# A change to a kernel

A Trainium2 kernel in raw Bass. Each change is traced through the code before it is run; then its result is given, and at the end why.

## The inputs

From the reference program:

~~~python
kernel_name = 'mk_prb_d1_jaxref_r4_92c536'
~~~

The reference program's inputs, by name, type and shape:

~~~text
L0_attn_x: float32 [4, 1024, 256]
L0_attn_W_qkv: float32 [256, 768]
L0_attn_b_qkv: float32 [768]
L0_attn_W_out: float32 [256, 256]
L0_attn_b_out: float32 [256]
L0_ffn_w_gate: float32 [16, 256]
L0_ffn_w1_e: float32 [16, 128, 256]
L0_ffn_w3_e: float32 [16, 128, 256]
L0_ffn_w2_e: float32 [16, 256, 128]
L0_ffn_w1_s: float32 [256, 256]
L0_ffn_w3_s: float32 [256, 256]
L0_ffn_w2_s: float32 [256, 256]
~~~

## The kernel

This version passes the check below. Parts that the changes do not touch are left out, as marked.

~~~python
from contextlib import ExitStack
import numpy as np
import concourse.bass as bass
# ... lines 4 to 9 stand in the diff
AX = mybir.AxisListType
P = 128
B, T, C = 4, 1024, 256
N = B * T
H, D = 16, 16
NT = N // P
TPB = T // P
CC = C // P
E, F = 16, 128
NS = 2
G, TOPG, TOPK = 4, 2, 4
# ... lines 21 to 23 left out
HG = 4
NG = B * H // HG
# ... lines 26 to 36 stand in the diff
        return
    eng.wait_ge(sem, n)
def wait_alone(eng, sem, n, passed):
    eng.wait_ge(sem, n)
    eng.sem_inc(passed, 1)
class Chain:
    def __init__(self, eng, sem, passed=None):
        self.eng, self.sem, self.passed, self.base, self.n = eng, sem, passed, 0, 0
    def link(self, ins):
        self.n += 1
        ins.then_inc(self.sem, 1)
        self.follow(self.passed)
# ... lines 49 to 61 left out
def steps(eng, n, per, total, work):
    deepest = max(lag for lag, _ in work)
    def round_(j, count=per):
        for s in range(count):
            for lag, part in work:
                k = j * per + s - lag
                if isinstance(k, int) and not 0 <= k < total:
                    continue
                part(k, (s - lag) % per, j + (s - lag) // per)
    round_(0)
    with eng.Fori(1, n) as j:
        round_(j)
    round_(n, deepest)
def stage_a(nc, x, w_qkvg, b_qkv, rope, s_q, s_k, s_v, s_xn, keep, first):
    W = 3 * C + E
    with ExitStack() as ctx:
        sb = lambda n, s, d=F32: ctx.enter_context(nc.sbuf_tensor(n, s, d))
        ps = lambda n, s: ctx.enter_context(nc.psum_tensor(n, s, F32))
        sem = lambda n: ctx.enter_context(nc.semaphore(n))
# ... lines 81 to 88 left out
        ident = keep["ident"]
# ... lines 90 to 95 left out
        xn = sb("xn_a", [P, 4, C])
        xt = sb("xt_a", [P, 2, CC, P])
        qks = sb("qks", [P, 2, 2 * C])
# ... lines 99 to 106 stand in the diff
            ex=[P, TPB, E], sc=[P, TPB, E], hi=[P, TPB * G, 2], lo=[P, TPB * G, 2], m1=[P, TPB * G],
            m2=[P, TPB * G], gs=[P, TPB, G], gt=[P, TPB, G, G], ge=[P, TPB, G, G], lt4=[P, G, G],
            rank=[P, TPB, G], ok=[P, TPB, G], ms=[P, TPB, E], top=[P, TPB, 8], a=[P, TPB, PAD + E], bq=[P, TPB, PAD + E],
# ... lines 110 to 114 left out
        pR = [ps(f"pR{i}", [P, 512]) for i in range(2)]
        x_in = [sem(f"x_in{b}") for b in range(B)]
        w_in, c_in, b_in, b3_in = sem("w_in"), sem("c_in"), sem("b_in"), sem("b3_in")
        id_ok, ones_ok, bp_ok = sem("id_ok"), sem("ones_ok"), sem("bp_ok")
        b0_ok, brest_ok, stats_ok = sem("b0_ok"), sem("brest_ok"), sem("stats_ok")
        dve_own, pool_own = sem("dve_own_a"), sem("pool_own_a")
        var_ok, std_ok = sem("var_ok"), sem("std_ok")
# ... lines 122 to 128 stand in the diff
        lg_ok, ex_ok, ex_used = sem("lg_ok"), sem("ex_ok"), sem("ex_used")
        sel_ok, mats_ok = sem("sel_ok"), sem("mats_ok")
# ... lines 131 to 137 stand in the diff
            sp.dma_start(xs[:, 0:TPB, :], x_tiles[0]).then_inc(x_in[0], 16)
            sp.dma_start(wsb[:], w_qkvg.rearrange("(c p) n -> p c n", p=P)).then_inc(w_in, 16)
            for b in range(1, B):
                sp.dma_start(xs[:, b * TPB:(b + 1) * TPB, :], x_tiles[b]).then_inc(x_in[b], 16)
# ... lines 142 to 145 left out
            def store_xn(k, t, b):
                sp.wait_ge(xn_ok, k + 1)
                sp.dma_start(s_xn[bass.ds(k * P, P), :], xn[:, t % 4, :]).then_inc(xn_out[t % 4], 16)
            def store_v(k, t, b):
# ... lines 150 to 179 stand in the diff
        def _(pool):
            own = Chain(pool, pool_own)
            own.link(nc.gpsimd.memset(ident[:], 0.0))
            nc.gpsimd.affine_select(out=ident[:], in_=ident[:], compare_op=ALU.not_equal, fill=1.0, base=0,
                                    pattern=[[-1, P]], channel_multiplier=1).then_inc(id_ok, 1)
            nc.gpsimd.memset(ones3[:], 1.0).then_inc(ones_ok, 1)
            nc.gpsimd.memset(vst[:], 1.0).then_inc(ones_ok, 1)
            nc.gpsimd.memset(keep["ones"][:], 1.0).then_inc(mats_ok, 1)
            below = keep["below"]
            own.link(nc.gpsimd.memset(below[:], 1.0))
# ... lines 190 to 197 stand in the diff
                pool.wait_ge(qks_ok, k + 1)
                need(pool, qr_ok, k - 1)
                src = qks[:, sl, :].rearrange("p (h d) -> p h d", d=D)
                dst = rs[:, sl, :].rearrange("p (h d) -> p h d", d=D)
                sn = ropesb[:, t, 1:2, :]
                hd = D // 2
                nc.gpsimd.tensor_tensor(dst[:, :, 0:hd], src[:, :, hd:D],
                                        sn[:, :, 0:hd].to_broadcast([P, 2 * H, hd]), ALU.mult)
                nc.gpsimd.tensor_tensor(dst[:, :, hd:D], src[:, :, 0:hd],
# ... lines 207 to 218 stand in the diff
            v = nc.vector
            v.memset(brow[:, 3 * C:W], 0.0).then_inc(b0_ok, 1)
# ... lines 221 to 223 left out
            v.tensor_tensor(brest[:], brow[:], bparts[0][:], ALU.subtract).then_inc(brest_ok, 1)
            dve.wait_ge(bp_ok, 2)
            dve.wait_ge(brest_ok, 1)
            v.tensor_tensor(bparts[2][:], brest[:], bparts[1][:], ALU.subtract).then_inc(bp_ok, 1)
            def spread(t0, t1):
# ... lines 229 to 231 left out
                v.tensor_scalar(var[:, t0:t1], mv[:, t0:t1, 1], EPS, None, ALU.add).then_inc(var_ok, 1)
# ... lines 233 to 255 left out
            def other_stats(k, t, b):
# ... lines 257 to 264 left out
                if t == 6:
# ... lines 266 to 270 left out
                    v.tensor_scalar(var[:, TPB:NT], mv[:, TPB:NT, 1], EPS, None, ALU.add).then_inc(var_ok, 1)
# ... lines 272 to 274 left out
            def normalise(k, t, b):
# ... lines 276 to 278 left out
                v.tensor_scalar(xn[:, t % 4, :], pick(xs[:, bass.ds(k, 1), :]),
                                pick(mv[:, bass.ds(k, 1), 0:1]), rstd[:, bass.ds(k, 1)],
                                ALU.subtract, ALU.mult).then_inc(xn_ok, 1)
            def rotate(k, t, b):
                dve.wait_ge(rc_ok, k + 1)
                dve.wait_ge(rs_ok, k + 1)
                need(dve, qrT_ok, k - 1)
# ... lines 286 to 296 stand in the diff
                for piece in {3: (0, 1), 4: (2, 3), 5: (4, 5), 6: (6,), 7: (7,)}.get(t, ()):
                    route(nc, dve, own, gb, keep, b, piece, ex_ok, ex_used, sel_ok, passed_dve)
                assert t != TPB - 1 or own.n == ROUTE_LINKS, own.n
            steps(dve, B, TPB, NT, [(0, normalise), (0, other_stats), (BACK, rest), (ROT, rotate), (TPB, routing)])
            own.base, own.n = setup + ROOT_LINKS + B * ROUTE_LINKS, 0
            dve.wait_ge(sel_ok, B)
            own.link(v.tensor_reduce(keep["cntf"][:], keep["sel"][:].rearrange("p n e -> p e n"), AX.X, ALU.add))
            v.tensor_copy(keep["cnt"][:], keep["cntf"][:])
        @block.scalar
        def _(act):
            act.wait_ge(b_in, 16)
            act.wait_ge(b0_ok, 1)
            nc.scalar.activation(bparts[0][:], brow[:], ACT.Copy).then_inc(bp_ok, 1)
# ... lines 310 to 314 left out
            def root(k, t, b):
# ... lines 316 to 318 left out
            def turn(k, t, b):
# ... lines 320 to 323 left out
            def take(k, t, b):
                act.wait_ge(qk_ok, k + 1)
                need(act, qr_ok, k - 1)
                nc.scalar.activation(qks[:, t % 2, :], pQ[t % 2][:, :], ACT.Copy).then_inc(qks_ok, 1)
# ... lines 328 to 334 left out
                if t == TPB - 1:
                    act.wait_ge(lg_ok, k + 1)
                    need(act, ex_used, b)
                    nc.scalar.activation(gb["ex"][:], lg[:, bass.ds(b * TPB, TPB), :], ACT.Exp, scale=-1.0)\
                        .then_inc(ex_ok, 1)
# ... lines 340 to 355 stand in the diff
            pe.wait_ge(ones_ok, 1)
            pe.wait_ge(w_in, 16)
            pe.wait_ge(b3_in, 48)
            def turn(k, t, b):
                pe.wait_ge(xn_ok, k + 1)
                need(pe, xt_ok, k - 1)
                for c in range(CC):
                    mm = pe.transpose(pT[t % 2][:, c * P:(c + 1) * P], xn[:, t % 4, c * P:(c + 1) * P], ident[:])
                mm.then_inc(xT_ok, 1)
            def project(k, t, b):
# ... lines 366 to 368 left out
                for c in range(CC):
                    mm = pe.matmul(pQ[t % 2][:, :], xt[:, t % 2, c, :], wsb[:, c, 0:2 * C],
                                   start=False, stop=(c == CC - 1))
                mm.then_inc(qk_ok, 1)
                need(pe, lg_ok, k - 1)
                pe.matmul(pV[t % 2][:, 0:C + E], ones3[:], bias3[:, 2 * C:W], start=True, stop=False)
                for c in range(CC):
                    mm = pe.matmul(pV[t % 2][:, 0:C + E], xt[:, t % 2, c, :], wsb[:, c, 2 * C:W],
                                   start=False, stop=(c == CC - 1))
# ... lines 378 to 390 stand in the diff
    tt = lambda o, x, y, op: own.link(v.tensor_tensor(o, x, y, op))
    bc = lambda a, shape: a.to_broadcast(shape)
    hi, lo, gs = gb["hi"], gb["lo"], gb["gs"]
    rows = bass.ds(b * TPB, TPB)
# ... lines 395 to 430 left out
        own.link(v.tensor_reduce(gb["cnt"][:], gb["a"][:, :, PAD:], AX.X, ALU.add))
        own.link(v.tensor_scalar(gb["cnt"][:], gb["cnt"][:], -1.0, float(TOPK), ALU.mult, ALU.add))
# ... lines 433 to 437 left out
        v.tensor_copy(keep["sel"][:, rows, :], gb["a"][:, :, PAD:]).then_inc(sel_ok, 1)
# ... lines 439 to 453 left out
def running_count(v, own, gb, name):
    for sh, src, dst in ((1, name, "c"), (2, "c", "ex2"), (4, "ex2", "c"), (8, "c", "ms")):
        to = gb[dst][:] if dst == "ms" else gb[dst][:, :, PAD:]
# ... lines 457 to 466 stand in the diff
        own.link(nc.gpsimd.tensor_tensor(a[..., 0:width], a[..., 0:width], a[..., width:2 * width], ALU.add))
def plan_counters(nc, own, plan, s_idx, zero_out, counters_ok):
# ... lines 469 to 477 left out
def plan_counts(nc, own, plan, keep, counters_ok, nt_ok):
    full = [P, E, NT]
    own.eng.wait_ge(counters_ok, 1)
# ... lines 481 to 483 left out
def plan_offsets(nc, own, plan, nt_ok, sums_ok):
    g = nc.gpsimd
    wait_alone(own.eng, nt_ok, 1, own.passed)
    for sh, src, dst in ((1, "nt", "c0"), (2, "c0", "c1"), (4, "c1", "c0"), (8, "c0", "c1")):
# ... lines 488 to 491 left out
    own.eng.sem_inc(sums_ok, 1)
def plan_places(nc, own, plan, keep):
    g = nc.gpsimd
    shape = [P, NT, TOPK, E]
# ... lines 496 to 501 left out
def plan_tiles(nc, own, plan, sums_ok, eid_ok):
    shape = [P, 2, E]
    own.eng.wait_ge(sums_ok, 1)
    own.link(nc.vector.tensor_tensor(plan["le"][:], plan["c1"][:].unsqueeze(1).to_broadcast(shape),
# ... lines 506 to 524 stand in the diff
def stage_b(nc, s_q, s_k, s_v, s_o, s_idx, w13, w2, w_out, b_out, keep, first):
# ... lines 526 to 548 stand in the diff
        st_ok, exp_ok, pv_ok = sem("st_ok"), sem("exp_ok"), sem("pv_ok")
        mx_full, mx_free = sem("mx_full"), sem("mx_free")
        mp_ok = sem("mp_ok")
        mrow_in = [sem(f"mrow_in{i}") for i in range(2)]
        osb_ok, rec_ok = sem("osb_ok"), sem("rec_ok")
        o_out = [sem(f"o_out{i}") for i in range(2)]
        pool_own, passed = sem("pool_own_b"), sem("passed_b")
# ... lines 556 to 571 left out
        FIRST = AHEAD + 1
        FIRST_ROWS = 18
        before = [sum(len(uses(i)) for i in range(k)) for k in range(QUADS + 1)]
        PER = before[QUADS]
        def place(g, k, i):
            return FIRST + g * PER + before[k] + i
        @block.sync
        def _(sp):
            def load(buf, gi):
                load_operands(sp, s_q, s_k, qt[buf], kt[buf], gi, qk_in[buf])
            def load_v(buf, j, gg):
# ... lines 583 to 589 stand in the diff
                sp.dma_start(dst.rearrange("(n p) c -> p n c", p=P),
                             on[:, half, :, :, :].rearrange("p n h d -> p n (h d)")).then_inc(o_out[half], 16)
# ... lines 592 to 611 left out
            def weights(g):
                w_in = keep["w_in"]
                if g == 0:
# ... lines 615 to 618 left out
                    sp.dma_start(keep["w13"][:], w13.rearrange("(c p) e n -> p c e n", p=P)).then_inc(w_in, 16)
                    return
                sp.dma_start(keep["w2"][:], w2).then_inc(w_in, 16)
                sp.dma_start(keep["w_out"][:], w_out.rearrange("(c p) n -> p c n", p=P)).then_inc(w_in, 16)
# ... lines 623 to 626 left out
                sp.wait_ge(plan_out[i], 64 * NT // 2)
            sp.dma_start(keep["idf"][:], s_idx.rearrange("(q a p) o -> a q (p o)", q=2, p=P)).then_inc(keep["idf_in"], 16)
# ... lines 629 to 656 stand in the diff
                nc.gpsimd.tensor_copy(plan["slot"][:, sl, :], keep["where"][:, bass.ds(n * TOPK, TOPK)])\
                    .then_inc(slot_ok, 1)
                nc.gpsimd.tensor_copy(plan["data"][:, sl:sl + 1], plan["tok"][:, bass.ds(n, 1)]).then_inc(slot_ok, 1)
                wait_alone(pool, slot_ok, 2 * (n + 1), passed)
                for k in range(TOPK):
                    pool.indirect_dma_start(
                        out=s_idx, out_offset=bass.IndirectOffsetOnAxis(ap=plan["slot"][:, sl, k:k + 1], axis=0),
                        in_=plan["data"][:, sl:sl + 1], in_offset=None).then_inc(plan_out[sl], 16)
            split(0, 0, 15)
            plan_offsets(nc, planned, plan, nt_ok, sums_ok)
            def body(j):
                for gg in range(2):
                    g = j * 2 + gg
                    for half in (1, 0):
# ... lines 671 to 677 left out
                        elif i == 1:
                            wait_alone(pool, zero_out, 16, passed)
# ... lines 680 to 683 left out
            for i in range(2):
                wait_alone(pool, plan_out[i], 64 * NT // 2, passed)
        @block.scalar
        def _(act):
            def body(j):
                for gg in range(2):
                    g = j * 2 + gg
                    for k in range(QUADS):
                        q = g * QUADS + k
# ... lines 693 to 726 stand in the diff
                nc.vector.reciprocal(rec[:].unsqueeze(2), o[:, :, D:VW]).then_inc(rec_ok, 1)
                dve.wait_ge(rec_ok, u + 1)
                need(dve, o_out[half], outs * 16)
                nc.vector.tensor_tensor(on[:, half, :, :, :].rearrange("p n h d -> p (n h) d"), o[:, :, 0:D],
                                        rec[:].unsqueeze(2).to_broadcast([P, 16, D]), ALU.mult).then_inc(mx_free, 1)
            planned = Chain(dve, plan_dve)
            for use in range(FIRST):
                n = use - (use > FIRST_ROWS)
                if use == FIRST_ROWS - 3:
                    dve.wait_ge(keep_ok, 1)
                    plan_counts(nc, planned, plan, keep, counters_ok, nt_ok)
# ... lines 738 to 744 stand in the diff
                    for k in range(QUADS):
                        if k in (SWITCH, SWITCH + 8):
                            need(dve, mp_ok, 2 * g + 1 + k // 8)
                        if isinstance(j, int) and gg == 0 and k == 3:
                            plan_tiles(nc, planned, plan, sums_ok, eid_ok)
                        for i, what in enumerate(uses(k)):
                            use = place(g, k, i)
                            slot = (FIRST + before[k] + i) % 2
                            if what == "out":
                                u = 2 * g + k // 8 - 1
                                half = (k // 8 + 1) % 2
                                if isinstance(u, int) and u < 0:
                                    dve.wait_ge(mx_full, use + 1)
                                    nc.vector.memset(rec[:], 1.0).then_inc(mx_free, 1)
                                    continue
                                normalise(use, slot, half, u, g - (1 if half else 0))
                            elif what == "rows":
# ... lines 762 to 768 stand in the diff
        def _(pe):
            def scores_max(buf, task, slot, use):
# ... lines 771 to 814 stand in the diff
                                   sel[:, n:n + 1, :].to_broadcast([P, NT - 1 - n, E]),
                                   start=False, stop=True, skip_group_check=True)
                    if n == NT - 2:
                        mm.then_inc(pre_ok, 1)
            for use in range(FIRST):
                for n in range(2 * use - 1, 2 * use + 1):
                    count_ahead(n)
                if use == FIRST_ROWS:
# ... lines 823 to 866 stand in the diff
                                turn_rows(slots[2], place(g, k, 2), 1 if k == ROWS1 else 0,
                                          2 * g + (1 if k == ROWS1 else 2))
            rounds(pe, NG // 2, body)
            pv(1, QUADS - 1, NG * QUADS - 1, 2 * NG - 1)
            end = FIRST + NG * PER
            turn_out(end % 2, end, 2 * NG - 1)
BUF_D, EARLY = 8, 4
def load_token_tile(eng, x, s_xn, s_o, keep, k, buf):
    rows = bass.ds(k * P, P)
    done = keep["in_ok"][buf]
    eng.dma_start(keep["xr"][:, buf, :], x.rearrange("b t c -> (b t) c")[rows, :]).then_inc(done, 16)
    eng.dma_start(keep["xo"][:, buf, 0, :], s_xn[rows, :]).then_inc(done, 16)
    eng.dma_start(keep["xo"][:, buf, 1, :], s_o[rows, :]).then_inc(done, 16)
def stage_c(nc, x, s_xn, s_o, s_idx, s_y, keep):
    PER, HALF = 8, 4
    with ExitStack() as ctx:
        sb = lambda n, s, d=F32: ctx.enter_context(nc.sbuf_tensor(n, s, d))
        sem = lambda n: ctx.enter_context(nc.semaphore(n))
        w13, w2, eid = keep["w13"], keep["w2"], keep["eid"]
        idf, idf_in = keep["idf"], keep["idf_in"]
        idx = sb("idx", [P, NX], U32)
        slot = sb("slot_c", [P, 2, HALF], U32)
# ... lines 889 to 894 left out
        ident = keep["ident"]
        pT, pG, pH, pY = ([ctx.enter_context(nc.psum_tensor(f"c_{n}{i}", [P, 512], F32)) for i in range(2)]
# ... lines 897 to 902 left out
        passed = sem("passed_c")
# ... lines 904 to 966 left out
        def _(pe):
# ... lines 968 to 979 left out
            def turn(k, t, j):
# ... lines 981 to 1004 left out
def stage_d(nc, x, s_xn, s_o, s_y, out, keep):
    PER, HALF, BUF = 8, 4, BUF_D
    used = lambda t, j, n: j * PER // n + t // n
    with ExitStack() as ctx:
        sb = lambda n, s, d=F32: ctx.enter_context(nc.sbuf_tensor(n, s, d))
        sem = lambda n: ctx.enter_context(nc.semaphore(n))
        w13, w2, wo, bo = keep["w13"], keep["w2"], keep["w_out"], keep["b_out"]
        xr, xo, in_ok = keep["xr"], keep["xo"], keep["in_ok"]
        xot = sb("xot", [P, BUF, 4, P])
        slot = sb("slot_d", [P, 2, HALF * TOPK], U32)
# ... lines 1015 to 1020 left out
        ident = keep["ident"]
        pT, pG, pH, pA = ([ctx.enter_context(nc.psum_tensor(f"d_{n}{i}", [P, 512], F32)) for i in range(2)]
# ... lines 1023 to 1028 left out
        dve_own, passed = sem("dve_own_d"), sem("passed_d")
# ... lines 1030 to 1047 left out
        def _(pool):
            def gather(k, t, j):
# ... lines 1050 to 1056 left out
                for n in range(TOPK):
                    place = (t % HALF) * TOPK + n
# ... lines 1059 to 1112 left out
        def _(pe):
            def turn(k, t, j):
                pe.wait_ge(in_ok[t % BUF], 48 * (used(t, j, BUF) + 1))
                need(pe, xt_ok, k - 1)
                for n in range(4):
                    mm = pe.transpose(pT[t % 2][:, n * P:(n + 1) * P],
                                      xo[:, t % BUF, n // 2, (n % 2) * P:(n % 2 + 1) * P], ident[:])
                mm.then_inc(xT_ok, 1)
            def up(k, t, j):
                pe.wait_ge(xt_ok, k + 1)
                need(pe, hb_ok, k - 1)
                for c in range(CC):
                    mm = pe.matmul(pG[t % 2][:, :], xot[:, t % BUF, c, :],
# ... lines 1126 to 1128 left out
            def turn_h(k, t, j):
                pe.wait_ge(hb_ok, k + 1)
                need(pe, ht_ok, k - 1)
                for n in range(NS):
                    mm = pe.transpose(pH[t % 2][:, n * P:(n + 1) * P], hb[:, t % 2, n, :], ident[:])
                mm.then_inc(hT_ok, 1)
            def down(k, t, j):
# ... lines 1136 to 1139 left out
                for n in range(NS):
                    mm = pe.matmul(pA[t % 2][:, 0:C], ht[:, t % 2, n, :], w2[:, E + n, :], start=False,
                                   stop=(n == NS - 1))
# ... lines 1143 to 1150 stand in the diff
    s_idx = nc.dram_tensor("s_idx", [NX * P, 1], F32).ap()
    s_y = nc.dram_tensor("s_y", [NX * P, C], F32).ap()
    with ExitStack() as ctx:
        sb = lambda n, shape, d=F32: ctx.enter_context(nc.sbuf_tensor(n, shape, d))
        keep = dict(
            sel=sb("sel", [P, NT, E], BF16),
            mk=sb("mk", [P, NT, TOPK, E]),
            wk=sb("wk", [P, NT, TOPK]),
            pre=sb("pre", [P, NT, E]),
            tot=sb("tot", [P, E]),
            cntf=sb("cntf", [P, E]), cnt=sb("cnt", [P, E], BF16),
            ones=sb("ones", [P, P], BF16), below=sb("below", [P, P], BF16),
            where=sb("where", [P, NT * TOPK], U32),
# ... lines 1164 to 1177 stand in the diff
        stage_d(nc, x, s_xn, s_o, s_y, out, keep)
def rope_table():
    inv = (1.0 / ROPE_BASE ** (np.arange(0, D, 2, dtype=np.float32) / np.float32(D))).astype(np.float32)
# ... lines 1181 to 1206 left out
~~~

## The check

Each version is built for the chip and then run in the instruction-level simulator with its race detector on. The run must end, and the outputs must be finite and agree with the reference within bounds. A version can fail by a data race, a semaphore race, a deadlock, NaN or inf, wrong values, a read of memory that it has not written, or a refusal by the build. The simulator fills memory that was never written with NaN and refuses most reads of bytes that still belong to an earlier tile.

## Change 1, to the kernel above

~~~diff
--- before.py
+++ after.py
@@ -4,6 +4,7 @@
 from concourse import mybir
 F32 = mybir.dt.float32
 BF16 = mybir.dt.bfloat16
+F32R = mybir.dt.float32r
 I32, U32 = mybir.dt.int32, mybir.dt.uint32
 ALU = mybir.AluOpType
 ACT = mybir.ActivationFunctionType
@@ -26,11 +27,13 @@
 GR = HG * D
 QH = T // 2
 VW = D + 1
-Q_PART = [0, 0, 0, 1, 1, 2]
-K_PART = [0, 1, 2, 0, 1, 0]
+PARTS = 2
+Q_PART = [0, 0, 1]
+K_PART = [0, 1, 0]
 TERMS = len(Q_PART)
 KR = TERMS * D
-MR = 3
+MR = PARTS
+LANE = 64
 SCALE = D ** -0.5
 def need(eng, sem, n):
     if isinstance(n, int) and n <= 0:
@@ -99,8 +102,7 @@
         rc = sb("rc", [P, 2, 2 * C])
         rs = sb("rs", [P, 2, 2 * C])
         qr = sb("qr", [P, 2, 2 * C])
-        r1 = sb("r1", [P, 2, 4, P])
-        stg = sb("stg", [P, 2, 3, 4, 4 * P], BF16)
+        stg = sb("stg", [P, 2, PARTS, 4, 4 * P], F32R)
         vst = sb("vst", [P, 2, H, VW])
         lg = sb("lg", [P, NT, E])
         gb = {n: sb("g_" + n, sh) for n, sh in dict(
@@ -122,7 +124,7 @@
         xn_ok, xT_ok, xt_ok = sem("xn_ok"), sem("xT_ok"), sem("xt_ok")
         qk_ok, qks_ok, vg_ok, vs_ok = sem("qk_ok"), sem("qks_ok"), sem("vg_ok"), sem("vs_ok")
         rc_ok, rs_ok, qr_ok, qrT_ok = sem("rc_ok"), sem("rs_ok"), sem("qr_ok"), sem("qrT_ok")
-        p1_ok, r1_ok, p2_ok, p3_ok = sem("p1_ok"), sem("r1_ok"), sem("p2_ok"), sem("p3_ok")
+        p1_ok, p2_ok = sem("p1_ok"), sem("p2_ok")
         st_out = [sem(f"st_out{i}") for i in range(2)]
         v_out = [sem(f"v_out{i}") for i in range(2)]
         xn_out = [sem(f"xn_out{i}") for i in range(4)]
@@ -131,7 +133,7 @@
         passed, passed_dve = sem("passed_a"), sem("passed_dve_a")
         block = ctx.enter_context(nc.Block())
         x_tiles = x.rearrange("b (n p) c -> b p n c", p=P)
-        TURN, PROJ, ROT, BACK, SPLIT = 2, 3, 4, 6, 7
+        TURN, PROJ, ROT, BACK = 2, 3, 4, 6
         @block.sync
         def _(sp):
             sp.dma_start(brow[:, 0:3 * C], b_qkv.rearrange("(a c) -> a c", a=1)).then_inc(b_in, 16)
@@ -150,30 +152,30 @@
                 sp.wait_ge(vs_ok, k + 1)
                 sp.dma_start(s_v[bass.ds(k * P, P), :, :], vst[:, t % 2, :, :]).then_inc(v_out[t % 2], 16)
             def store_parts(k, t, b):
-                if isinstance(k, int) and k == NT - SPLIT + 1:
+                if isinstance(k, int) and k == NT - BACK + 1:
                     for i in range(2):
-                        sp.wait_ge(st_out[i], 12 * 16 * (B - 1))
-                    load_operands(sp, s_q, s_k, first["qt"], first["kt"], 0, first["qk_in"])
+                        sp.wait_ge(st_out[i], STORES * 16 * (B - 1))
+                    load_operands(sp, s_q, s_k, first["qt"], first["kt"][0], 0, first["qk_in"])
                 if t % 4 != 3:
                     return
                 hh = t // 4
-                sp.wait_ge(p3_ok, k + 1)
+                sp.wait_ge(p1_ok, k + 1)
                 sp.wait_ge(p2_ok, k + 1)
-                for part in range(3):
+                for part in range(PARTS):
                     for blk in range(4):
                         heads = slice((blk % 2) * H // 2, (blk % 2 + 1) * H // 2)
                         if blk < 2:
                             dst = s_q[hh, bass.ds(b, 1), part, :, heads, :]
                         else:
                             dst = s_k[bass.ds(b, 1), part, :, heads, hh * QH:(hh + 1) * QH]
-                        sp.dma_start(dst.rearrange("b d h t -> (b h) d t"), stg[:, hh, part, blk, :])\
+                        sp.dma_start(dst.rearrange("b d h t -> (b h) d t"), stg[:, hh, part, blk, :].bitcast(F32))\
                             .then_inc(st_out[hh], 16)
-            steps(sp, B, TPB, NT, [(0, store_xn), (PROJ, store_v), (SPLIT, store_parts)])
+            steps(sp, B, TPB, NT, [(0, store_xn), (PROJ, store_v), (BACK, store_parts)])
             for i in range(2):
                 sp.wait_ge(v_out[i], 16 * NT // 2)
             load_values(sp, s_v, first["vt"], 0, 0, first["v_in"])
             for i in range(2):
-                sp.wait_ge(st_out[i], 12 * 16 * B)
+                sp.wait_ge(st_out[i], STORES * 16 * B)
                 sp.wait_ge(xn_out[2 * i], 16 * NT // 4)
                 sp.wait_ge(xn_out[2 * i + 1], 16 * NT // 4)
         @block.gpsimd
@@ -190,8 +192,11 @@
             nc.gpsimd.affine_select(out=below[:], in_=below[:], compare_op=ALU.is_gt, fill=0.0, base=0,
                                     pattern=[[1, P]], channel_multiplier=-1).then_inc(mats_ok, 1)
             pool.wait_ge(mats_ok, 2)
-            nc.gpsimd.memset(first["kt"][KR:KR + MR, :, :], 1.0).then_inc(mats_ok, 1)
-            pool.wait_ge(mats_ok, 3)
+            for buf in range(2):
+                for par in range(2):
+                    rows = slice(par * LANE + LANE // 2, (par + 1) * LANE)
+                    nc.gpsimd.memset(first["kt"][buf][rows, :, :].bitcast(F32), -1.0).then_inc(mats_ok, 1)
+            pool.wait_ge(mats_ok, 6)
             pool.wait_ge(c_in, 16)
             def sines(k, t, b):
                 sl = t % 2
@@ -207,12 +212,7 @@
                                         sn[:, :, hd:D].to_broadcast([P, 2 * H, hd]), ALU.mult).then_inc(rs_ok, 1)
                 nc.gpsimd.tensor_tensor(rc[:, sl, :].rearrange("p (h d) -> p h d", d=D), src,
                                         ropesb[:, t, 0:1, :].to_broadcast([P, 2 * H, D]), ALU.mult).then_inc(rc_ok, 1)
-            def part3(k, t, b):
-                sl, hh, c0 = t % 2, t // 4, (t % 4) * P
-                pool.wait_ge(p2_ok, k + 1)
-                nc.gpsimd.tensor_tensor(stg[:, hh, 2, :, c0:c0 + P], r1[:, sl, :, :],
-                                        stg[:, hh, 1, :, c0:c0 + P], ALU.subtract).then_inc(p3_ok, 1)
-            steps(pool, B, TPB, NT, [(SPLIT, part3), (PROJ, sines)])
+            steps(pool, B, TPB, NT, [(PROJ, sines)])
         @block.vector
         def _(dve):
             own = Chain(dve, dve_own)
@@ -286,11 +286,9 @@
                 v.tensor_tensor(qr[:, t % 2, :], rc[:, t % 2, :], rs[:, t % 2, :], ALU.add).then_inc(qr_ok, 1)
             def rest(k, t, b):
                 dve.wait_ge(p1_ok, k + 1)
-                need(dve, p3_ok, k - 1)
-                need(dve, p2_ok, k - 1)
                 c0 = (t % 4) * P
-                v.tensor_tensor(r1[:, t % 2, :, :], pR[t % 2][:, :].rearrange("p (k n) -> p k n", k=4),
-                                stg[:, t // 4, 0, :, c0:c0 + P], ALU.subtract).then_inc(r1_ok, 1)
+                v.tensor_tensor(stg[:, t // 4, 1, :, c0:c0 + P], pR[t % 2][:, :].rearrange("p (k n) -> p k n", k=4),
+                                stg[:, t // 4, 0, :, c0:c0 + P].bitcast(F32), ALU.subtract).then_inc(p2_ok, 1)
             def routing(k, t, b):
                 if t == 3:
                     own.base, own.n = setup + ROOT_LINKS + b * ROUTE_LINKS, 0
@@ -340,16 +338,12 @@
             def part1(k, t, b):
                 act.wait_ge(qrT_ok, k + 1)
                 if t % 4 == 0:
-                    need(act, st_out[t // 4], b * 12 * 16)
+                    need(act, st_out[t // 4], b * STORES * 16)
                 c0 = (t % 4) * P
                 nc.scalar.activation(stg[:, t // 4, 0, :, c0:c0 + P],
                                      pR[t % 2][:, :].rearrange("p (k n) -> p k n", k=4), ACT.Copy)\
                     .then_inc(p1_ok, 1)
-            def part2(k, t, b):
-                act.wait_ge(r1_ok, k + 1)
-                c0 = (t % 4) * P
-                nc.scalar.activation(stg[:, t // 4, 1, :, c0:c0 + P], r1[:, t % 2, :, :], ACT.Copy).then_inc(p2_ok, 1)
-            steps(act, B, TPB, NT, [(0, root), (BACK, part1), (TURN, turn), (SPLIT, part2), (PROJ, take)])
+            steps(act, B, TPB, NT, [(0, root), (BACK, part1), (TURN, turn), (PROJ, take)])
         @block.tensor
         def _(pe):
             pe.wait_ge(id_ok, 1)
@@ -378,13 +372,14 @@
                 mm.then_inc(vg_ok, 1)
             def back(k, t, b):
                 pe.wait_ge(qr_ok, k + 1)
-                need(pe, r1_ok, k - 1)
+                need(pe, p2_ok, k - 1)
                 for blk in range(4):
                     mm = pe.transpose(pR[t % 2][:, blk * P:(blk + 1) * P], qr[:, t % 2, blk * P:(blk + 1) * P],
                                       ident[:])
                 mm.then_inc(qrT_ok, 1)
             steps(pe, B, TPB, NT, [(BACK, back), (TURN, turn), (PROJ, project)])
 ROOT_LINKS, ROUTE_LINKS = 5, 42
+STORES = 4 * PARTS
 PAD = 8
 def route(nc, dve, own, gb, keep, b, piece, ex_ok, ex_used, sel_ok, passed):
     v = nc.vector
@@ -457,10 +452,18 @@
         own.link(v.tensor_tensor(to, gb[src][:, :, PAD:], gb[src][:, :, PAD - sh:PAD - sh + E], ALU.add))
 QUADS = 16
 KC = T // P
-LOAD = 16 * 9
+LOAD = 16 * 12
 AHEAD = 20
 SWITCH = (32 - AHEAD) // 2
 ROWS1, ROWS0 = SWITCH, SWITCH + 8
+ORDER = [2, 3, 0, 1]
+RING = [[0, 1, 2, 0], [1, 2, 0, 1]]
+def place_of(task):
+    half, pair, qi, par = task // 16, task % 16 // 8, task % 8 // 2, task % 2
+    return half, par, pair, qi
+def column(task):
+    half, par, pair, qi = place_of(task)
+    return par * 8 + pair * 4 + qi
 def halve(nc, own, a, width):
     while width > 1:
         width //= 2
@@ -506,19 +509,20 @@
                                      plan["tile"][:].unsqueeze(2).to_broadcast(shape), ALU.is_le))
     own.link(nc.vector.tensor_reduce(plan["eidf"][:], plan["le"][:], AX.X, ALU.add))
     nc.vector.tensor_scalar(plan["eidc"][:], plan["eidf"][:], float(E - 1), None, ALU.min).then_inc(eid_ok, 1)
-Q_RUNS = [(0, 1, 3), (1, 1, 2), (2, 1, 1)]
-K_RUNS = [(0, 3, 1), (0, 2, 1), (0, 1, 1)]
+Q_RUNS = [(0, 1, 2), (1, 1, 1)]
+K_RUNS = [(0, 2, 1), (0, 1, 1)]
 def load_operands(eng, s_q, s_k, qt, kt, gi, done):
     for src, dst, runs in ((s_q[0], qt[:, 0, :, :], Q_RUNS), (s_q[1], qt[:, 1, :, :], Q_RUNS), (s_k, kt, K_RUNS)):
-        row = 0
-        for part, count, rep in runs:
-            heads = bass.ds(gi % 4 * HG, HG)
-            parts = src[bass.ds(gi // 4, 1), part:part + count, :, heads, :].rearrange("b a d h t -> (b a) d (h t)")
-            if rep > 1:
-                parts = parts.to_broadcast([rep, D, parts.shape[2]])
-            end = row + count * rep * D
-            eng.dma_start(dst[row:end], parts).then_inc(done, 16)
-            row = end
+        for par in range(2):
+            row = par * LANE
+            for part, count, rep in runs:
+                heads = bass.ds(gi % 4 * HG + par * HG // 2, HG // 2)
+                parts = src[bass.ds(gi // 4, 1), part:part + count, :, heads, :].rearrange("b a d h t -> (b a) d (h t)")
+                if rep > 1:
+                    parts = parts.to_broadcast([rep, D, parts.shape[2]])
+                end = row + count * rep * D
+                eng.dma_start(dst[row:end].bitcast(F32), parts).then_inc(done, 16)
+                row = end
 def load_values(eng, s_v, vt, j, gg, done):
     eng.dma_start(vt[:, :, :], s_v[bass.ds((j // 2) * T, T), bass.ds((j % 2) * 2 * HG + gg * HG, HG), :]
                   .rearrange("(n p) h w -> p n (h w)", p=P)).then_inc(done, 16)
@@ -526,23 +530,20 @@
     with ExitStack() as ctx:
         sb = lambda n, s, d=F32: ctx.enter_context(nc.sbuf_tensor(n, s, d))
         sem = lambda n: ctx.enter_context(nc.semaphore(n))
-        qt = [first["qt"], sb("qt1", [P, 2, HG, QH], BF16)]
-        kt = [first["kt"], sb("kt1", [P, HG, T], BF16)]
+        qt = [first["qt"], sb("qt1", [P, 2, HG // 2, QH], F32R)]
+        kt = first["kt"]
         vt = [first["vt"], sb("vt1", [P, KC, HG * VW])]
         pr = sb("pr", [P, 8, QH])
         mx = sb("mx", [P, 2, 16])
-        mrest = sb("mrest", [P, 16])
-        mp = sb("mp", [P, 2, 3, 16], BF16)
-        mrow = sb("mrow", [48, 2, P], BF16)
+        mp = sb("mp", [P, 2, 2, PARTS, 8], F32R)
+        mrow = sb("mrow", [16 * PARTS, 2, P], F32R)
         osb = sb("osb", [P, QH])
         rec = sb("rec", [P, 16])
         on = sb("on", [P, 2, 4, HG, D])
-        identb = sb("identb", [P, P], BF16)
         ident = keep["ident"]
         pm = [ctx.enter_context(nc.psum_tensor(f"pm{i}", [P, 2, 512], F32)) for i in range(2)]
-        pst = [ctx.enter_context(nc.psum_tensor(f"pst{i}", [P, 512], F32)) for i in range(2)]
-        po = [ctx.enter_context(nc.psum_tensor(f"po{i}", [P, 512], F32)) for i in range(2)]
-        id_ok, row1_ok, po_ok = sem("idb_ok"), sem("row1_ok"), sem("po_ok")
+        pst = [ctx.enter_context(nc.psum_tensor(f"pst{i}", [P, 512], F32)) for i in range(3)]
+        po = ctx.enter_context(nc.psum_tensor("po", [P, 512], F32))
         qk_in = [first["qk_in"], sem("qk_in1")]
         v_in = [first["v_in"], sem("v_in1")]
         pre_ok, keep_ok = sem("pre_ok"), sem("keep_ok")
@@ -583,7 +584,10 @@
                 load_values(sp, s_v, vt[buf], j, gg, v_in[buf])
             def rows(use, half, buf):
                 sp.wait_ge(mx_free, use + 1)
-                sp.dma_start(qt[buf][KR:KR + MR, half, :, :], mrow[:, half, :]).then_inc(mrow_in[half], 16)
+                for par in range(2):
+                    at, n = par * LANE + KR, 8 * PARTS
+                    sp.dma_start(qt[buf][at:at + MR, half, :, :].bitcast(F32),
+                                 mrow[par * n:(par + 1) * n, half, :].bitcast(F32)).then_inc(mrow_in[half], 16)
             def store(use, half, j, gg):
                 sp.wait_ge(mx_free, use + 1)
                 dst = s_o[bass.ds((j // 2) * T + half * QH, QH), bass.ds((j % 2) * 2 * GR + gg * GR, GR)]
@@ -629,28 +633,20 @@
             store(FIRST + NG * PER, 1, NG // 2 - 1, 1)
             for i in range(2):
                 sp.wait_ge(o_out[i], 16 * NG)
-            sp.wait_ge(mrow_in[0], 16 * (NG + 1))
+            sp.wait_ge(mrow_in[0], 32 * (NG + 1))
             sp.wait_ge(eid_in, 32)
         @block.gpsimd
         def _(pool):
             own = Chain(pool, pool_own, passed)
-            own.link(nc.gpsimd.memset(identb[:], 0.0))
-            nc.gpsimd.affine_select(out=identb[:], in_=identb[:], compare_op=ALU.not_equal, fill=1.0, base=0,
-                                    pattern=[[-1, P]], channel_multiplier=1).then_inc(id_ok, 1)
-            wait_alone(pool, id_ok, 1, passed)
-            nc.gpsimd.memset(kt[1][KR:KR + MR, :, :], 1.0).then_inc(row1_ok, 1)
-            wait_alone(pool, row1_ok, 1, passed)
-            start = own.n
             planned = Chain(pool, plan_own, passed)
             plan_counters(nc, planned, plan, s_idx, zero_out, counters_ok)
             def split(n, half, last_use):
-                own.base, own.n = start + n * 4, 0
+                own.base, own.n = n, 0
                 wait_alone(pool, mx_free, last_use + 1, passed)
-                own.link(nc.gpsimd.tensor_scalar(mp[:, half, 0, :], mx[:, half, :], -1.0, 0.0, ALU.mult, ALU.add))
-                own.link(nc.gpsimd.tensor_tensor(mrest[:], mx[:, half, :], mp[:, half, 0, :], ALU.add))
-                own.link(nc.gpsimd.tensor_scalar(mp[:, half, 1, :], mrest[:], -1.0, 0.0, ALU.mult, ALU.add))
-                own.link(nc.gpsimd.tensor_tensor(mrest[:], mrest[:], mp[:, half, 1, :], ALU.add))
-                nc.gpsimd.tensor_scalar(mp[:, half, 2, :], mrest[:], -1.0, 0.0, ALU.mult, ALU.add).then_inc(mp_ok, 1)
+                whole = mx[:, half, :].rearrange("p (u c) -> p u c", u=2)
+                own.link(nc.gpsimd.tensor_copy(mp[:, half, :, 0, :], whole))
+                nc.gpsimd.tensor_tensor(mp[:, half, :, 1, :], whole, mp[:, half, :, 0, :].bitcast(F32), ALU.subtract)\
+                    .then_inc(mp_ok, 1)
             def send(n, sl, uses):
                 if not (isinstance(uses, int) and uses == 0):
                     wait_alone(pool, plan_out[sl], 64 * uses, passed)
@@ -693,34 +689,33 @@
                         need(act, pv_ok, q - 1)
                         for i in range(4):
                             act.wait_ge(st_ok, q * 4 + i + 1)
-                            nc.scalar.activation(pr[:, (k % 2) * 4 + i, :], pst[i % 2][:, :], ACT.Exp, scale=SCALE)\
-                                .then_inc(exp_ok, 1)
-                            if k % 8 == 1 and i == 1:
+                            nc.scalar.activation(pr[:, (k % 2) * 4 + ORDER[i], :], pst[RING[k % 2][i]][:, :], ACT.Exp,
+                                                 scale=SCALE).then_inc(exp_ok, 1)
+                            if k % 8 == 0 and i == 1:
                                 u = 2 * g + k // 8 - 1
                                 if not (isinstance(u, int) and u < 0):
-                                    take_o(u, (k // 8 + 1) % 2)
-            def take_o(u, half):
+                                    take_o(u)
+            def take_o(u):
                 act.wait_ge(pv_ok, 8 * (u + 1))
-                nc.scalar.activation(osb[:, :], po[half][:, :], ACT.Copy).then_inc(osb_ok, 1)
+                nc.scalar.activation(osb[:, :], po[:, :], ACT.Copy).then_inc(osb_ok, 1)
             act.wait_ge(pre_ok, 1)
-            nc.scalar.activation(keep["tot"][:], pst[1][:, 0:E], ACT.Copy).then_inc(keep_ok, 1)
+            nc.scalar.activation(keep["tot"][:], pst[2][:, 0:E], ACT.Copy).then_inc(keep_ok, 1)
             act.wait_ge(pre_ok, 2)
-            nc.scalar.activation(keep["pre"][:].rearrange("p n e -> p (n e)"), po[1][:, :], ACT.Copy)\
+            nc.scalar.activation(keep["pre"][:].rearrange("p n e -> p (n e)"), po[:, :], ACT.Copy)\
                 .then_inc(keep_ok, 1)
-            act.wait_ge(po_ok, 1)
             rounds(act, NG // 2, body)
-            take_o(2 * NG - 1, 1)
+            take_o(2 * NG - 1)
         @block.vector
         def _(dve):
-            nc.vector.memset(po[0][:, :], 0.0).then_inc(po_ok, 1)
-            def maximum(use, slot, half, col):
+            def maximum(use, slot, task):
+                half, col = task // 16, column(task)
                 dve.wait_ge(mx_full, use + 1)
                 nc.vector.tensor_reduce(mx[:, half, col:col + 1], pm[slot][:, :, :].rearrange("p a n -> p (a n)"),
                                         AX.X, ALU.max).then_inc(mx_free, 1)
             def maxrows(use, slot, half, sent):
                 dve.wait_ge(mx_full, use + 1)
-                need(dve, mrow_in[half], 16 * sent)
-                nc.vector.tensor_copy(mrow[:, half, :], pm[slot][0:48, 0, 0:P]).then_inc(mx_free, 1)
+                need(dve, mrow_in[half], 32 * sent)
+                nc.vector.tensor_copy(mrow[:, half, :], pm[slot][0:16 * PARTS, 0, 0:P]).then_inc(mx_free, 1)
             def normalise(use, slot, half, u, outs):
                 dve.wait_ge(mx_full, use + 1)
                 o = pm[slot][:, 0, :].rearrange("p (m w) -> p m w", w=32)
@@ -738,7 +733,7 @@
                 if use == FIRST_ROWS:
                     maxrows(use, use % 2, 0, 0)
                 else:
-                    maximum(use, use % 2, n // 16, n % 16)
+                    maximum(use, use % 2, n)
             def body(j):
                 for gg in range(2):
                     g = j * 2 + gg
@@ -762,7 +757,7 @@
                                 half = 1 if k == ROWS1 else 0
                                 maxrows(use, slot, half, g if half else g + 1)
                             else:
-                                maximum(use, slot, what // 16, what % 16)
+                                maximum(use, slot, what)
             rounds(dve, NG // 2, body)
             normalise(FIRST + NG * PER, (FIRST + NG * PER) % 2, 1, 2 * NG - 1, NG - 1)
         @block.tensor
@@ -771,44 +766,47 @@
                 for kk in range(2):
                     max_half(buf, task, slot, use, kk)
             def max_half(buf, task, slot, use, kk):
-                half, h, qi = task // 16, task % 16 // 4, task % 4
+                half, par, pair, qi = place_of(task)
                 if kk == 0:
                     need(pe, mx_free, use - 1)
-                mm = pe.matmul(pm[slot][:, kk, :], qt[buf][0:KR, half, h, qi * P:(qi + 1) * P],
-                               kt[buf][0:KR, h, kk * 512:(kk + 1) * 512], start=True, stop=True)
+                rows = slice(par * LANE, par * LANE + KR)
+                mm = pe.matmul(pm[slot][:, kk, :], qt[buf][rows, half, pair, qi * P:(qi + 1) * P],
+                               kt[buf][rows, pair, kk * 512:(kk + 1) * 512], start=True, stop=True)
                 if kk == 1:
                     mm.then_inc(mx_full, 1)
             def turn_rows(slot, use, half, n):
                 need(pe, mx_free, use - 1)
                 pe.wait_ge(mp_ok, n + 1)
-                pe.matmul(pm[slot][0:48, 0, 0:P], mp[:, half, :, :].rearrange("p a c -> p (a c)"), identb[:],
-                          start=True, stop=True).then_inc(mx_full, 1)
+                pe.matmul(pm[slot][0:16 * PARTS, 0, 0:P], mp[:, half, :, :, :].rearrange("p u a c -> p (u a c)").bitcast(F32),
+                          ident[:], start=True, stop=True).then_inc(mx_full, 1)
             def turn_out(slot, use, u):
                 need(pe, mx_free, use - 1)
                 pe.wait_ge(osb_ok, u + 1)
                 for n in range(4):
                     mm = pe.transpose(pm[slot][:, 0, n * P:(n + 1) * P], osb[:, n * P:(n + 1) * P], ident[:])
                 mm.then_inc(mx_full, 1)
-            def scores(buf, half, kc, h, s):
-                need(pe, exp_ok, s - 1)
-                pe.matmul(pst[h % 2][:, :], kt[buf][0:KR + MR, h, kc * P:(kc + 1) * P],
-                          qt[buf][0:KR + MR, half, h, :], start=True, stop=True)\
+            def scores(buf, k, i, q):
+                half, kc, h, s = k // 8, k % 8, ORDER[i], 4 * q + i
+                need(pe, exp_ok, s - 1 if k % 2 == 0 and i < 2 else s - 2)
+                par, pair = h // 2, h % 2
+                rows = slice(par * LANE, par * LANE + KR + MR)
+                pe.matmul(pst[RING[k % 2][i]][:, :], kt[buf][rows, pair, kc * P:(kc + 1) * P],
+                          qt[buf][rows, half, pair, :], start=True, stop=True)\
                     .then_inc(st_ok, 1)
             def pv(buf, k, q, u):
                 pe.wait_ge(exp_ok, 4 * (q + 1))
                 if k % 8 == 0:
-                    need(pe, osb_ok, u - 1)
+                    need(pe, osb_ok, u)
                 for h in range(HG):
-                    mm = pe.matmul(po[k // 8][32 * h:32 * h + VW, :], vt[buf][:, k % 8, h * VW:(h + 1) * VW],
+                    mm = pe.matmul(po[32 * h:32 * h + VW, :], vt[buf][:, k % 8, h * VW:(h + 1) * VW],
                                    pr[:, (k % 2) * 4 + h, :], start=(k % 8 == 0), stop=(k % 8 == 7),
                                    tile_position=(0, 32 * h))
                 mm.then_inc(pv_ok, 1)
-            pe.wait_ge(id_ok, 1)
             pe.wait_ge(qk_in[0], LOAD)
-            sel, pre = keep["sel"], po[1][:, :].rearrange("p (n e) -> p n e", e=E)
+            sel, pre = keep["sel"], po[:, :].rearrange("p (n e) -> p n e", e=E)
             def count_ahead(n):
                 if n < 0:
-                    pe.matmul(pst[1][:, 0:E], keep["ones"][:], keep["cnt"][:], start=True, stop=True).then_inc(pre_ok, 1)
+                    pe.matmul(pst[2][:, 0:E], keep["ones"][:], keep["cnt"][:], start=True, stop=True).then_inc(pre_ok, 1)
                     pe.matmul(pre, keep["below"][:], sel[:], start=True, stop=True)
                 elif n < NT - 1:
                     mm = pe.matmul(pre[:, n + 1:NT, :], keep["ones"][:],
@@ -823,44 +821,39 @@
                     turn_rows(use % 2, use, 0, 0)
                 else:
                     scores_max(0, use - (use > FIRST_ROWS), use % 2, use)
-            pe.wait_ge(po_ok, 1)
             pe.wait_ge(keep_ok, 2)
             def body(j):
                 for gg in range(2):
                     g = j * 2 + gg
                     for k in range(QUADS):
                         q = g * QUADS + k
-                        half, kc = k // 8, k % 8
                         if k == 0:
-                            pe.wait_ge(mrow_in[0], 16 * (g + 1))
+                            pe.wait_ge(mrow_in[0], 32 * (g + 1))
                             pe.wait_ge(v_in[gg], 16 * (j + 1))
                         if k == 8:
-                            pe.wait_ge(mrow_in[1], 16 * (g + 1))
+                            pe.wait_ge(mrow_in[1], 32 * (g + 1))
                         if k == SWITCH:
-                            if isinstance(g, int) and g == 0:
-                                pe.wait_ge(row1_ok, 1)
                             pe.wait_ge(qk_in[1 - gg], LOAD * (j + 1 + gg))
                         mbuf = gg if k < SWITCH else 1 - gg
                         us = uses(k)
                         slots = [(FIRST + before[k] + i) % 2 for i in range(len(us))]
-                        scores(gg, half, kc, 0, 4 * q)
-                        scores(gg, half, kc, 1, 4 * q + 1)
+                        scores(gg, k, 0, q)
                         max_half(mbuf, us[0], slots[0], place(g, k, 0), 0)
+                        scores(gg, k, 1, q)
                         max_half(mbuf, us[0], slots[0], place(g, k, 0), 1)
-                        max_half(mbuf, us[1], slots[1], place(g, k, 1), 0)
-                        scores(gg, half, kc, 2, 4 * q + 2)
-                        max_half(mbuf, us[1], slots[1], place(g, k, 1), 1)
-                        scores(gg, half, kc, 3, 4 * q + 3)
                         if not (isinstance(q, int) and q == 0):
                             pb, pk = (gg, k - 1) if k else (1 - gg, QUADS - 1)
                             pv(pb, pk, q - 1, 2 * g + pk // 8 if k else 2 * g - 1)
+                        max_half(mbuf, us[1], slots[1], place(g, k, 1), 0)
+                        scores(gg, k, 2, q)
+                        max_half(mbuf, us[1], slots[1], place(g, k, 1), 1)
+                        scores(gg, k, 3, q)
                         if len(us) == 3:
                             if us[2] == "out":
                                 u = 2 * g + k // 8 - 1
                                 if isinstance(u, int) and u < 0:
                                     need(pe, mx_free, place(g, k, 2) - 1)
-                                    pe.matmul(pm[slots[2]][:, 0, 0:P], identb[:], identb[:], start=True,
-                                              stop=True).then_inc(mx_full, 1)
+                                    pe.transpose(pm[slots[2]][:, 0, 0:P], ident[:], ident[:]).then_inc(mx_full, 1)
                                 else:
                                     turn_out(slots[2], place(g, k, 2), u)
                             else:
@@ -1143,8 +1136,8 @@
                 mm.then_inc(pa_ok, 1)
             steps(pe, NT // PER, PER, NT, [(0, turn), (DOWN, down), (HT, turn_h), (UP, up)])
 def program(nc, x, w_qkvg, b_qkv, rope, w13, w2, w_out, b_out, out):
-    s_q = nc.dram_tensor("s_q", [2, B, 3, D, H, QH], BF16).ap()
-    s_k = nc.dram_tensor("s_k", [B, 3, D, H, T], BF16).ap()
+    s_q = nc.dram_tensor("s_q", [2, B, PARTS, D, H, QH], F32).ap()
+    s_k = nc.dram_tensor("s_k", [B, PARTS, D, H, T], F32).ap()
     s_v = nc.dram_tensor("s_v", [N, H, VW], F32).ap()
     s_xn = nc.dram_tensor("s_xn", [N, C], F32).ap()
     s_o = nc.dram_tensor("s_o", [N, C], F32).ap()
@@ -1164,14 +1157,15 @@
             eid=sb("eid", [1, 2 * P], I32),
             ident=sb("ident", [P, P]),
             idf=sb("idf", [NX // 2, 2, P]), idf_in=ctx.enter_context(nc.semaphore("idf_in")),
-            w13=sb("w13s", [P, CC, E + NS, 2 * F]), w2=sb("w2s", [P, E + NS, C]),
-            w_out=sb("wos", [P, CC, C]), b_out=sb("bos", [P, C]),
             in_ok=[ctx.enter_context(nc.semaphore(f"in_ok{i}")) for i in range(BUF_D)],
             w_in=ctx.enter_context(nc.semaphore("w_in_c")))
         first = dict(
-            qt=sb("qt0", [P, 2, HG, QH], BF16), kt=sb("kt0", [P, HG, T], BF16), vt=sb("vt0", [P, KC, HG * VW]),
+            qt=sb("qt0", [P, 2, HG // 2, QH], F32R), kt=[sb(f"kt{i}", [P, HG // 2, T], F32R) for i in range(2)],
+            vt=sb("vt0", [P, KC, HG * VW]),
             qk_in=ctx.enter_context(nc.semaphore("qk_in0")), v_in=ctx.enter_context(nc.semaphore("v_in0")))
         stage_a(nc, x, w_qkvg, b_qkv, rope, s_q, s_k, s_v, s_xn, keep, first)
+        keep.update(w13=sb("w13s", [P, CC, E + NS, 2 * F]), w2=sb("w2s", [P, E + NS, C]),
+                    w_out=sb("wos", [P, CC, C]), b_out=sb("bos", [P, C]))
         stage_b(nc, s_q, s_k, s_v, s_o, s_idx, w13, w2, w_out, b_out, keep, first)
         keep.update(xr=sb("xr", [P, BUF_D, C]), xo=sb("xo", [P, BUF_D, 2, C]))
         stage_c(nc, x, s_xn, s_o, s_idx, s_y, keep)
~~~

### Trace

1. Hunks in order.
 - Constants: F32R; PARTS=2, three terms, KR=48, MR=2, LANE=64.
 - Stage a: `stg` becomes F32R with 2 parts; `r1`, `part2`, `part3`, `r1_ok` and `p3_ok` go. SPLIT lag becomes BACK; `p2_ok` moves to DVE's `rest`; STORES=8. Both `kt` buffers get -1 rows, with `mats_ok` reaching 6.
 - LOAD=16*12; ORDER, RING, `place_of` and `column` are new; `load_operands` fills two lanes.
 - Stage b: `qt`, `kt`, `mp`, `mrow` become F32R; `pst` has 3 banks, `po` one; `identb`, `po_ok`, `row1_ok` and the `po` memset go. `mrow_in` counts in 32s. `take_o` and `pv` move earlier.
 - Program: scratch DRAM becomes F32; the weight tensors are allocated after stage a.

2. Operand layout. Q runs (0,1,2),(1,1,1) give parts 0,0,1; K runs (0,2,1),(0,1,1) give 0,1,0. Each lane holds 48 rows at 0 and at 64, matching KR. Loads: Q 2 halves x 2 lanes x 2 runs = 8, K 2x2 = 4, total 12, so LOAD is right. Heads: lane par takes heads 2par and 2par+1, and `par, pair = h // 2, h % 2` agrees.

3. Who writes rows 48-49 and 112-113 of `kt`? The memset covers 32..63 and 96..127 with -1, and loads then overwrite 32..47 and 96..111. Is the memset ahead of the first load? `pool.wait_ge(mats_ok, 6)` (1+1+4 increments) precedes `sines`, which feeds `rotate`, `back`, `part1` and the stores. SP loads only after `st_out` has reached 8*16*3=384. The chain orders it for buffer 0. Buffer 1 was filled by the same waited memsets before the stage b loads.

4. Stage a dependencies after the removals. `back(k)` needs `p2_ok >= k-1`, so DVE has read pR of k-2; DVE itself waited on `p1_ok`, so ACT's read is done as well. Is `stg` part 1 overwritten under a store? ACT waits `b * STORES * 16` on `st_out` at t%4==0, and DVE follows through `p1_ok`, so the reuse is ordered. SP waits both `p1_ok` and `p2_ok` at k+1. Eight DMAs of 16 per half and batch equal STORES*16. The removed `p3_ok` and `p2_ok` waits guarded only `r1`, which no longer exists.

5. Early load: `k == NT - BACK + 1` = 27. The epilogue runs s=0..5 with k=26..31, so integer 27 does occur. By then batches 0..2 have been stored (the last at k=23), so 384 is reachable, and group 0 belongs to batch 0. No hang there.

6. Deadlock in stage a? PE's `back` (lag 6) needs `qr_ok` from `rotate` (lag 4), two rounds earlier. ACT's part1, then DVE's rest, follow in the same round, and neither waits for anything later in that round.

7. The max rows. `column` gives par*8+pair*4+qi; over 16 tasks of a half these are all distinct. `mp` flattens (u a c) into 32 rows: u*16+a*8+c. `mrow[par*16:(par+1)*16]` flattens as a, pair, qi, n; the target `[2, 2, 512]` reads the same order. The sign: `mp` is now +m and `kt` holds -1, so the product subtracts m. Any rounding of m is common to all keys of a query and cancels in the normalisation.

8. Counts there. Each `rows` issues two DMAs of 16, so 32. PE waits 32*(g+1), DVE 32*sent, SP 32*(NG+1): each wait asks for the full sum of everything issued so far, so partial completions cannot satisfy it. `split` makes one link, and `own.base = n` asks for `pool_own` n+1, which is right with the two start-up links gone.

9. The pst ring. Banks over two quads: 0 1 2 0, 1 2 0 1, then 0 1 2 0. At s=8 bank 0 was last used by s=6, needing `exp_ok >= 7` = s-1; s=9, bank 1 last s=7, needs 8 = s-1. At s=10 bank 2 was used by s=5: s-2=8 suffices. At s=3 bank 0 was used by s=0: s-2=1 suffices. The condition `k % 2 == 0 and i < 2` picks exactly those cases, and ACT reads the same RING entry and writes `ORDER[i]`.

10. Row tiles at 0 and 64: could both write one bank together? The Trainium skill's PSUM page says different row tiles in one bank and quadrant collide. For pst, the exp between two writes of a bank separates them; for pm, `need(pe, mx_free, use - 1)` does. The two kk halves share a row tile and use separate banks.

11. One `po` bank with the memset gone: does ACT copy unwritten rows? `pv` writes 17 of each 32 partitions, and `take_o` copies 128. The matmul into `pre` with `below` covers [P, 512] of `po` first, so the gap rows hold finite counts; those become columns 17..31 after `turn_out`, which `normalise` never reads. `pre` is evacuated before `pe.wait_ge(keep_ok, 2)`, and only then do scores and pv run.

12. `po` reuse. At k=8, g=0, PE issues pv(7) (needs exp_ok 32) before scores 2; ACT at i==1 waits `pv_ok` 8, then copies, giving osb_ok=1. At k=9 pv(8) has u=1 and needs `osb_ok >= 1`. At k=0, g=1, u=1 waits 16, supplied by pv(15) in that round. Does ACT stall PE? PE reaches pv without scores 2 or 3, so no cycle. The last `take_o(31)` waits 256 = 16 groups x 16 quads, met by the trailing `pv`.

13. `osb` overwrite while `turn_out` reads: ACT's next `take_o` follows a later pv's increment, and matmuls complete in program order on that engine per the Trainium skill. The `uses` table is left out, but both copies are a half apart.

14. PSUM: pm 4 + pst 3 + po 1 = 8 banks. SBUF: in stage a `stg` rises 24 to 32 KiB, `r1` frees 4, `kt` adds 8, and 57 KiB of weights leave. In stage b growth is negligible. The weights now share bytes with stage a buffers, as other stage b tensors do.

15. Legality of F32R. The DMA page makes any float32r destination a cast, barred from HWDGE; loads, the row DMAs and the stores all bitcast to F32. `turn_rows` uses F32 for both operands. Score operands are F32R on both sides, from rows at 0 or 64. Whether the builder wants every float32r operand's producer typed so, the Trainium skill does not say. The DMA'd values were rounded by ACT, DVE or Pool, and -1 is exact.

16. Precision: two rounded parts with terms 00, 01 and 10 drop only the product of the two remainders, near fp32 level.

17. Weighing: the riskiest access is the single `po` bank, closed by `need(pe, osb_ok, u)`; the builder's view of float32r remains as residual risk. The forecast is a pass.

Verdict before the run: it passes the check (chance of passing: 77 in 100).

### Result

The version passed the check. It also gave the right result on a Trainium2 chip.

## Why change 1 passed

A near version failed with a data race:

~~~text
RaceCondition: Single-core race (core 0)
WRITE(kt1) without proper synchronization with prior op WRITE(kt1) which is Pool instruction #111, but this WRITE is only synchronized with Pool instructions through #110. The current op is SDMA packets on HWDGE queue of SP (qSPDynamicHW) engines 0,1,2,3,4,5,6,7,8,9,10,11,12,13,14,15 (#160 on engine 0).
Prior Instruction I-2301 :  PL Memset out=[dt.float32@kt1_set+65536:[[2048, 32], [1, 2048]]] mode=Const constant=3212836864  update:S[row1_ok]++1
[cut]
~~~

From that version to this one (the hunks that bear on the fault; 2 others are left out):

~~~diff
--- before.py
+++ after.py
@@ -193,8 +193,9 @@
                                     pattern=[[1, P]], channel_multiplier=-1).then_inc(mats_ok, 1)
             pool.wait_ge(mats_ok, 2)
-            for par in range(2):
-                rows = slice(par * LANE + LANE // 2, (par + 1) * LANE)
-                nc.gpsimd.memset(first["kt"][rows, :, :].bitcast(F32), -1.0).then_inc(mats_ok, 1)
-            pool.wait_ge(mats_ok, 4)
+            for buf in range(2):
+                for par in range(2):
+                    rows = slice(par * LANE + LANE // 2, (par + 1) * LANE)
+                    nc.gpsimd.memset(first["kt"][buf][rows, :, :].bitcast(F32), -1.0).then_inc(mats_ok, 1)
+            pool.wait_ge(mats_ok, 6)
             pool.wait_ge(c_in, 16)
             def sines(k, t, b):
@@ -531,5 +532,5 @@
         sem = lambda n: ctx.enter_context(nc.semaphore(n))
         qt = [first["qt"], sb("qt1", [P, 2, HG // 2, QH], F32R)]
-        kt = [first["kt"], sb("kt1", [P, HG // 2, T], F32R)]
+        kt = first["kt"]
         vt = [first["vt"], sb("vt1", [P, KC, HG * VW])]
         pr = sb("pr", [P, 8, QH])
@@ -639,8 +639,4 @@
         def _(pool):
             own = Chain(pool, pool_own, passed)
-            for par in range(2):
-                rows = slice(par * LANE + LANE // 2, (par + 1) * LANE)
-                nc.gpsimd.memset(kt[1][rows, :, :].bitcast(F32), -1.0).then_inc(row1_ok, 1)
-            wait_alone(pool, row1_ok, 2, passed)
             planned = Chain(pool, plan_own, passed)
             plan_counters(nc, planned, plan, s_idx, zero_out, counters_ok)
@@ -838,6 +834,4 @@
                             pe.wait_ge(mrow_in[1], 32 * (g + 1))
                         if k == SWITCH:
-                            if isinstance(g, int) and g == 0:
-                                pe.wait_ge(row1_ok, 2)
                             pe.wait_ge(qk_in[1 - gg], LOAD * (j + 1 + gg))
                         mbuf = gg if k < SWITCH else 1 - gg
@@ -1167,5 +1161,6 @@
             w_in=ctx.enter_context(nc.semaphore("w_in_c")))
         first = dict(
-            qt=sb("qt0", [P, 2, HG // 2, QH], F32R), kt=sb("kt0", [P, HG // 2, T], F32R), vt=sb("vt0", [P, KC, HG * VW]),
+            qt=sb("qt0", [P, 2, HG // 2, QH], F32R), kt=[sb(f"kt{i}", [P, HG // 2, T], F32R) for i in range(2)],
+            vt=sb("vt0", [P, KC, HG * VW]),
             qk_in=ctx.enter_context(nc.semaphore("qk_in0")), v_in=ctx.enter_context(nc.semaphore("v_in0")))
         stage_a(nc, x, w_qkvg, b_qkv, rope, s_q, s_k, s_v, s_xn, keep, first)
~~~

The easiest break is the fill of `kt`. `rows = slice(par * LANE + LANE // 2, (par + 1) * LANE)` covers partitions 32..63 and 96..127, while `load_operands` writes K terms into 0..47 and 64..111. Fill and load overlap on 32..47 and 96..111, so the fill must finish before the DMA writes. In the starting kernel KR was 96 and MR 3, so the fill of 96..98 lay clear of loads into 0..95.

The near version filled `kt[1]` in stage b on Pool. Its only consumers of `row1_ok` were Pool's `wait_alone(pool, row1_ok, 2, passed)` and PE's wait at `SWITCH`; SP waited for neither. The message names that pair: memset I-2301, constant 3212836864 (-1.0), start 65536 = 32 rows of 2048, updating `row1_ok`, against an SP DMA write to `kt1` synchronised with Pool only through #110, the memset being #111.

Here both buffers are filled in stage a and `pool.wait_ge(mats_ok, 6)` stands before `sines`. From there `rs_ok`/`rc_ok`, `qr_ok`, `qrT_ok` and `p1_ok` lead to SP's `sp.wait_ge(p1_ok, k + 1)`, ahead of any later `kt[1]` load. The rule, from the message and the code: an overwriting DMA needs its issuer ordered after the earlier write. The near version on a chip: not run.

The trace in hindsight. The forecast was right. Step 3 decided it: it saw the overlap and followed `mats_ok` to SP for both buffers. Two steps contain false words. Step 8, "the two start-up links gone": one `own.link` went, the `identb` memset; `affine_select` raised `id_ok` and the `kt` memset `row1_ok`. Step 4, "guarded only `r1`": `sp.wait_ge(p3_ok, k + 1)` guarded part 2 of `stg`, and `pool.wait_ge(p2_ok, k + 1)` its part 1; both uses were removed. Step 13 leaned on the left-out `uses`, and step 14's sharing of bytes between weights and stage a buffers on precedent. The result settles step 15's doubt about float32r producers: the build accepted them and the chip gave right values.

To carry over. When a constant fill is widened so that it overlaps rows a DMA later loads, check that the queue issuing the load is ordered after the fill; a wait on the engine that reads the buffer does not order the two writes.
